# A change to a kernel

A Trainium2 kernel in raw Bass. Each change is traced through the code before it is run; then its result is given, and at the end why.

## The inputs

The reference program's inputs, by name, type and shape:

~~~text
L0_attn_a_x: float32 [8, 512, 128]
L0_attn_a_w_qkv: float32 [384, 128]
L0_attn_a_b_qkv: float32 [384]
L0_attn_a_w_out: float32 [128, 128]
L0_attn_a_b_out: float32 [128]
L0_attn_b_Wq: float32 [128, 128]
L0_attn_b_Wk: float32 [128, 128]
L0_attn_b_Wv: float32 [128, 128]
L0_attn_b_Wo: float32 [128, 128]
L0_ffn_w_gate: int32 [384, 128]
L0_ffn_w_up: int32 [384, 128]
L0_ffn_w_down: int32 [128, 384]
~~~

## The kernel

This version passes the check below. Parts that the changes do not touch are left out, as marked.

~~~python
import math
from contextlib import ExitStack
import concourse.bass as bass
from concourse import mybir
ALU = mybir.AluOpType
ACT = mybir.ActivationFunctionType
F32 = mybir.dt.float32
BF16 = mybir.dt.bfloat16
I32 = mybir.dt.int32
AX_X = mybir.AxisListType.X
P = 128
EPS = 1e-5
NEG = -1e30
QSCALE = 8.0 ** -0.5
CLIP = 1e-8
LOG_CLIP = math.log(CLIP)
DMA = 16
def hybrid_block(nc, x, w_qkv, b_qkv, w_out, b_out, wq_b, wk_b, wv_b, wo_b, w_gate, w_up, w_down, out):
    B, T, D = x.shape
    H, HD = 16, D // 16
    NT = T // P
    FC = w_gate.shape[0] // P
    RATIO = min(8, max(1, T // 64))
    L = T // RATIO
    GPT = P // RATIO
    HH = min(128, int(T * 0.1))
    NK = L + HH
    assert D == P and T == 512 and NK <= P
    Q_PART = (0, 0, 1, 1, 0, 2)
    K_PART = (0, 1, 0, 1, 2, 0)
    NPAIR = len(Q_PART)
    AL = 4
    A_SC = AL + NPAIR * HD
    A_MX = A_SC + 3
    B_SC = NPAIR * HD
    B_MX = B_SC + 3
    HF = P // 2
    H2 = H // 2
    FIRST_TILES = (((0, None),), ((1, None),), ((0, 3), (0, 1)), ((1, 3), (1, 1)), ((0, 2), (1, 2)))
    NF = len(FIRST_TILES)
    TILES = (((0, 0),), ((1, 0), (3, T - P)), ((2, 0),))
    WIDTH = (T, T, T - 2 * P)
    SHARE = (1, 1, 2)
    with ExitStack() as ctx:
        def sb(name, shape, dt=F32):
            return ctx.enter_context(nc.sbuf_tensor(name, shape, dt))
        def sem(name):
            return ctx.enter_context(nc.semaphore(name))
        bank = [ctx.enter_context(nc.psum_tensor(f"bank{i}", [P, 512], F32)) for i in range(8)]
# ... lines 50 to 84 left out
        XN = (0, 1, 1, 1)
        qf = sb("qf", [P, 2, T])
        rest = sb("rest", [P, 2, T])
        part = sb("part", [P, 2, 3, T], BF16)
# ... lines 89 to 129 left out
        NE = 8
        E = setup[:, :].rearrange("p (n t) -> p n t", n=NE)
        alibi = setup[0:1, 22 * P:].bitcast(BF16).rearrange("p (a t) -> p a t", a=AL + 1)
        NS = 4
# ... lines 134 to 136 left out
        Z = [sb(f"Z{s}", [P, H, NT]) for s in range(2)]
# ... lines 138 to 160 left out
        part_dram = [nc.dram_tensor(f"part_dram{s}", [B, P, 2, 3, T], BF16, kind="Internal").ap() for s in range(2)]
        x2_dram = nc.dram_tensor("x2_dram", [B, T, D], F32, kind="Internal").ap()
        nm_dram = [nc.dram_tensor(f"nm_dram{s}", [B, H, 3, T], BF16, kind="Internal").ap() for s in range(2)]
        kcp_dram = nc.dram_tensor("kcp_dram", [B, P, 3, NK], BF16, kind="Internal").ap()
# ... lines 165 to 180 left out
        s_kd = sem("small_key_parts_in_dram")
        s_pd = [sem(f"parts_in_dram{s}") for s in range(2)]
        s_stack = [[sem(f"stacks_loaded{s}_half{f}") for f in range(2)] for s in range(2)]
        s_nd = [sem(f"maxima_in_dram{s}") for s in range(2)]
# ... lines 185 to 191 left out
        s_hi = [sem(f"high_and_mid_parts{s}") for s in range(2)]
        s_rest = [sem(f"rests_and_low_parts{s}") for s in range(2)]
        s_nm = sem("causal_maxima_joined")
        s_ma = [sem(f"maxima_act_parts{s}") for s in range(2)]
# ... lines 196 to 230 left out
        def stack_rows(st_, j, base):
            return st_[base + j * HD:base + (j + 1) * HD, :, :]
# ... lines 233 to 259 left out
                    sp.dma_start(kst[0][A_SC + r:A_SC + r + 1, :, :], ones_row).then_inc(s_rows, DMA)
                    sp.dma_start(kcst[B_SC + r:B_SC + r + 1, :, :],
                                 alibi[:, AL:AL + 1, 0:NK].broadcast_to([1, H, NK])).then_inc(s_rows, DMA)
            @block.gpsimd
            def _(pool):
                pool.memset(identf[:, :], 0.0)
                pool.memset(onesf[:, :], 1.0)
                pool.memset(maskw[:, :, :], 0.0)
                pool.memset(maskr[:, :, :], 0.0)
                pool.memset(tri[:, :], 1.0)
                pool.memset(neghalf[:, :], -0.5)
                pool.memset(eps[:, :], EPS)
                pool.memset(vA[:, :, :, :], 1.0)
                pool.memset(vsm[:, :, :], 1.0)
                pool.memset(alibi[:, AL:AL + 1, :], 1.0)
                pool.memset(group[:, :, :], 1.0).then_inc(s_const, 1)
                pool.wait_ge(s_const, 1)
                pool.affine_select(out=identf[:, :], in_=identf[:, :], compare_op=ALU.not_equal, fill=1.0, base=0,
                                   pattern=[[-1, P]], channel_multiplier=1)
                pool.affine_select(out=maskw[:, 0, 1:HF], in_=maskw[:, 0, 1:HF], compare_op=ALU.not_equal, fill=1.0,
                                   base=-1, pattern=[[-1, HF - 1]], channel_multiplier=1)
                pool.affine_select(out=maskw[:, 0, HF:P], in_=maskw[:, 0, HF:P], compare_op=ALU.not_equal, fill=1.0,
                                   base=0, pattern=[[0, HF]], channel_multiplier=1)
                pool.affine_select(out=maskw[:, 1, HF:P], in_=maskw[:, 1, HF:P], compare_op=ALU.not_equal, fill=1.0,
                                   base=0, pattern=[[-1, HF]], channel_multiplier=1)
                pool.affine_select(out=maskw[:, 2, 0:HF], in_=maskw[:, 2, 0:HF], compare_op=ALU.not_equal, fill=1.0,
                                   base=0, pattern=[[-1, HF]], channel_multiplier=1)
                pool.affine_select(out=maskw[:, 3, HF:P - 1], in_=maskw[:, 3, HF:P - 1], compare_op=ALU.not_equal,
                                   fill=1.0, base=0, pattern=[[-1, HF - 1]], channel_multiplier=1)
                pool.affine_select(out=maskw[:, 3, 0:HF], in_=maskw[:, 3, 0:HF], compare_op=ALU.not_equal, fill=1.0,
                                   base=1 - HF, pattern=[[0, HF]], channel_multiplier=1)
                pool.affine_select(out=maskr[:, 1, :], in_=maskr[:, 1, :], compare_op=ALU.is_ge, fill=NEG, base=0,
                                   pattern=[[1, HF]], channel_multiplier=-1)
                pool.affine_select(out=maskr[:, 2, :], in_=maskr[:, 2, :], compare_op=ALU.is_ge, fill=NEG, base=0,
                                   pattern=[[-1, HF]], channel_multiplier=1)
                pool.affine_select(out=maskr[:, 0, :], in_=maskr[:, 0, :], compare_op=ALU.is_ge, fill=NEG, base=0,
                                   pattern=[[1, HF]], channel_multiplier=-1)
                pool.affine_select(out=maskr[:, 3, :], in_=maskr[:, 3, :], compare_op=ALU.is_ge, fill=NEG, base=0,
                                   pattern=[[-1, HF]], channel_multiplier=1).then_inc(s_const, 1)
                pool.wait_ge(s_const, 2)
                pool.affine_select(out=maskr[:, 0, :], in_=maskr[:, 0, :], compare_op=ALU.not_equal, fill=NEG, base=0,
                                   pattern=[[0, HF]], channel_multiplier=1)
                pool.affine_select(out=maskr[:, 3, :], in_=maskr[:, 3, :], compare_op=ALU.not_equal, fill=NEG,
                                   base=1 - HF, pattern=[[0, HF]], channel_multiplier=1)
                pool.affine_select(out=tri[:, :], in_=tri[:, :], compare_op=ALU.is_gt, fill=0.0, base=0,
                                   pattern=[[-1, P]], channel_multiplier=1)
                pool.affine_select(out=group[:, :, :], in_=group[:, :, :], compare_op=ALU.is_ge, fill=0.0, base=0,
                                   pattern=[[P, NT], [-RATIO, L]], channel_multiplier=1).then_inc(s_const, 1)
                pool.wait_ge(s_const, 3)
                pool.affine_select(out=group[:, :, :], in_=group[:, :, :], compare_op=ALU.is_ge, fill=0.0,
                                   base=RATIO - 1, pattern=[[-P, NT], [RATIO, L]], channel_multiplier=-1)
                pool.iota(iota_i[:, :], pattern=[[1, HH]], base=0, channel_multiplier=0)
                pool.iota(alibi_i[:, 0, :], pattern=[[-256, T // 256], [0, 256]], base=0, channel_multiplier=0)
                pool.iota(alibi_i[:, 1, :], pattern=[[0, T // 256], [-1, 256]], base=0, channel_multiplier=0)
                pool.iota(alibi_i[:, 2, :], pattern=[[256, T // 256], [0, 256]], base=0, channel_multiplier=0)
                pool.iota(alibi_i[:, 3, :], pattern=[[0, T // 256], [1, 256]], base=0, channel_multiplier=0
                          ).then_inc(s_const, 1)
            @block.scalar
            def _(act):
                act.preload_act_table_set("natural_log_exp_and_others")
                for n, dst in enumerate((wqkvT[:, 0:P], wqkvT[:, P:2 * P], wqkvT[:, 2 * P:3 * P], woutT[:, :])):
                    act.wait_ge(s_wtr, n + 1)
                    act.activation(dst, bank[n][:, 0:P], ACT.Copy).then_inc(s_wev, 1)
                for i, w in enumerate((wgT, wuT, wdT)):
                    for c in range(FC):
                        n = 4 + i * FC + c
                        act.wait_ge(s_wtr, n + 1)
                        act.activation(w[:, c, :], bank[n % 8][:, 0:P], ACT.Copy).then_inc(s_wev, 1)
            @block.vector
            def _(dve):
                dve.memset(quads[:, :], 0.0).then_inc(s_cdve, 1)
                dve.wait_ge(s_cdve, 1)
                for q in range(NT):
                    last = dve.memset(quads[32 * q:32 * q + 1, :], 1.0)
                last.then_inc(s_cdve, 1)
                dve.wait_ge(s_const, 4)
                dve.tensor_copy(iota_f[:, :], iota_i[:, :]).then_inc(s_cdve, 1)
                dve.tensor_copy(alibi[:, 0:AL, :], alibi_i[:, :, :]).then_inc(s_cdve, 1)
                dve.wait_ge(s_w, 14 * DMA)
                dve.memset(bank[5][:, :], 0.0)
                dve.memset(bank[6][:, :], 0.0)
                dve.tensor_scalar(bqs[:, :], bqk[:, 0:1], QSCALE, None, ALU.mult).then_inc(s_cdve, 1)
                dve.tensor_scalar(wfp[:, :, :], wint[:, :, :], 1.0 / 127.0, None, ALU.mult).then_inc(s_wfp, 1)
            @block.tensor
            def _(pe):
                pe.wait_ge(s_const, 4)
                pe.wait_ge(s_w, 14 * DMA)
                for n in range(4):
                    pe.transpose(bank[n][:, 0:P], wload[:, n, :], identf[:, :]).then_inc(s_wtr, 1)
                pe.wait_ge(s_wfp, 1)
                for i in range(3):
                    for c in range(FC):
                        n = 4 + i * FC + c
                        if n >= 8:
                            pe.wait_ge(s_wev, n - 7)
                        pe.transpose(bank[n % 8][:, 0:P], wfp[:, i, c * P:(c + 1) * P], identf[:, :]).then_inc(s_wtr, 1)
                pe.wait_ge(s_wev, 4 + 3 * FC)
        RING = (bank[0], bank[1])
        INFL = bank[6]
        RN = len(RING)
        QROWS = 32
        HPQ = P // QROWS
        NG = H // HPQ
        NMAIN = NT * H
        INFL_LAG = 5
        LEAD = 1
        STT_LAG = 2
        N1 = NF * H2
        GANG = [(c, j) for c in range(3) for j in range(0, HPQ, SHARE[c])]
        G2 = len(GANG)
        N2 = G2 * NG
        CHUNK_END = [max(i for i, (e, _) in enumerate(GANG) if e == c) for c in range(3)]
        FIRST = 52
        FRONT = -1000
        HEAD_START = 10
        X_LOAD = FRONT - 62
        P_STATS = FRONT - 39
        P_TURN = FRONT - 34
        P_Q, P_K = FRONT - 32, FRONT - 28
        P_STORE = FRONT - 22
        P_HALF = (FRONT - 12, FRONT + 8)
        P_V = 24
        A1_AT = FRONT
        A_JOIN = (FRONT + 21, FRONT + 41)
        A_TMAX = (FRONT + 23, FRONT + 43)
        A_ROWS = (FRONT + 27, FRONT + 47)
        FRONT_END = FRONT + 60
        A2_AT = (31, 41, 51, 61)
        WEIGH = tuple(A2_AT[g] + (6, 10, 12)[c] for g in range(NG) for c in range(3))
        X_AGAIN = 47
        XBO = 58
        A_OUT, A_PROJ, A_STATS, A_LNT = 79, 82, 84, 89
        A_GATE, A_UP, A_DOWN = (91, 93, 95), (97, 99, 101), 104
        F_STATS, F_LNT = 106, 111
        F_Q, F_K, F_KTOK, F_VTOK = 113, 115, 117, 119
        F_STORE = 120
        F_HALF = (122, 130)
        C_SQ = (120, 122)
        C_N2 = 123
        C_NT = (137, 148)
        C_WT, C_KW, C_SUM = 170, 176, 180
        M_AT = 128
        M_END = M_AT + NMAIN
        R_COL, R_ROW, R_PICK = M_END + 6, M_END + 10, M_END + 17
        K_PARTS = R_PICK + 2
        K_LOAD = 221
        S_QLOAD = (223,) * (B - 1) + (M_END + 4,)
        V_PLACE = 228
        S1_AT = 232
        S_TMAX = 250
        S_ROWS = 254
        S2_AT = tuple(263 + 6 * g for g in range(NG))
        S_X2 = 292
        S_OUT, S_PROJ, S_STATS, S_LNT = 294, 300, 307, 313
        S_GATE, S_UP, S_DOWN = (315, 317, 319), (321, 323, 325), 328
        S_STORE = 330
        SLOTS = FIRST + NMAIN * (B - 1) + S_STORE + 2
        LATE = B - 3
        ALONE = ((0, 0), (1, 0), (2, 0), (3, B - 1))
        def slot(b, a):
            if a < FRONT_END:
                a -= FRONT + (0 if b else HEAD_START)
            elif b == B - 3 and a >= S2_AT[0]:
                a = S2_AT[0] + 2 + (a - S2_AT[0]) // 2 if a < S_OUT else a - 10
            elif b == B - 2 and V_PLACE - 4 <= a < S_OUT:
                a = (V_PLACE - 4 + (a - V_PLACE + 4) // 4 if a < S1_AT else V_PLACE - 2 + (a - S1_AT) // 2
                     if a < S_TMAX - 2 else a - 14 if a < S_ROWS + 1 else 241 + (a - S_ROWS) // 2 if a < S2_AT[0]
                     else 246 + (a - S2_AT[0]) // 2)
            elif b == B - 2 and a >= S_OUT:
                a -= 12
            return FIRST + NMAIN * b + a
        LEAVE = tuple(a + 13 for a in A2_AT), tuple(a + 7 for a in S2_AT)
        TURN = tuple(a + 15 for a in A2_AT), tuple(a + 9 for a in S2_AT)
        OUT_AT, PROJ_AT = (A_OUT, S_OUT), (A_PROJ, S_PROJ)
        GATE, UP, DOWN = (A_GATE, S_GATE), (A_UP, S_UP), (A_DOWN, S_DOWN)
        STATS, LN_TURN = (P_STATS, A_STATS, F_STATS, S_STATS), (P_TURN, A_LNT, F_LNT, S_LNT)
        uses = []
        def use(k, b, a, *name):
            uses.append(((slot(b, a), b, a), k, name))
        for b in range(B):
            for u in range(4):
                use(None, b, LN_TURN[u], "ln", u, b)
            for c in range(2):
                use(None, b, (P_Q, P_K)[c], "qk", 0, c, b)
                use(None, b, (F_Q, F_K)[c], "qk", 1, c, b)
                use(None, b, (F_KTOK, F_VTOK)[c], "tok", c, b)
                use(None, b, C_NT[c], "norm", c, b)
                use(None, b, A_TMAX[c], "tmax", 0, c, b)
            use(None, b, P_V, "v", b)
            use(None, b, S_TMAX, "tmax", 1, 0, b)
            for u in range(N1):
                use((3, 0)[u % 2] if b < 2 else 3, b, A1_AT + u, "a1", b, u)
            for u in range(N2):
                a = A2_AT[u // G2] + u % G2
                use((4, 1)[u % 2] if slot(b, a) < FIRST + M_AT - 4 else 4, b, a, "a2", b, u)
            for h in range(H):
                use((3, 4)[h % 2] if b >= LATE else 3, b, S1_AT + h, "s1", b, h)
                use((3, 4)[h % 2] if b >= LATE else 4, b, S2_AT[h // HPQ] + h % HPQ, "s2", b, h)
            for g in range(NG):
                use(5, b, WEIGH[3 * g], "heads", 0, g, b)
                use(5, b, S2_AT[g] + 6, "heads", 1, g, b)
            for k in range(2):
                for g in range(NG):
                    use(None, b, TURN[k][g], "turn", k, g, b)
                use(None, b, OUT_AT[k], "out", k, b)
                use(None, b, PROJ_AT[k], "proj", k, b)
                for c in range(FC):
                    use(None, b, GATE[k][c], "gate", k, c, b)
                    use(None, b, UP[k][c], "up", k, c, b)
                use(None, b, DOWN[k], "down", k, b)
            use(None, b, C_WT, "wt", b)
            use(None, b, C_SUM, "sum", b)
            use(None, b, R_COL, "col", b)
            use(None, b, R_ROW, "row", b)
            use(None, b, R_PICK, "pick", b)
        uses.sort(key=lambda e: e[0])
        place, when = {}, {}
        written = {k: 0 for k in range(8)}
        others = 0
        for moment, k, name in uses:
            if k is None:
                k = (7, 2)[others % 2]
                others += 1
            place[name] = (k, written[k])
            when[name] = moment
            written[k] += 1
        def at(*name):
            return place[name][0]
        def count(*name):
            return place[name][1] + 1
        def last_before(name_, *kinds):
            found = [name for moment, _, name in uses if moment < when[name_] and name[:len(name) - 1] in kinds]
            return found[-1] if found else None
        def ahead(b, mine, theirs):
            return sum((slot(v, theirs), v, theirs) < (slot(b, mine), b, mine) for v in range(B))
        def gang_tile(u):
            c, j = GANG[u % G2]
            return u // G2, c, range(j, j + SHARE[c])
        def half_heads(f):
            return slice(f * H2, (f + 1) * H2)
        def small_room(b, h):
            return pT[:, h % HPQ, 0:T] if b >= LATE and h // HPQ % 2 else p2[h % HPQ][:, :]
        steps_of = {g: [] for g in range(SLOTS + 1)}
        for b in range(B):
            for a in (*range(X_LOAD, FRONT_END), *range(P_V, S_STORE + 2)):
                if slot(b, a) >= 0:
                    steps_of[slot(b, a)].append((b, a))
        def own_slots(g):
            return sorted(steps_of[g])
        def main_tile(g):
            n = g - FIRST - M_AT
            return (n // NMAIN, n % NMAIN // NT, n % NT, n) if 0 <= n < NMAIN * B else None
        with nc.Block() as block:
            @block.sync
            def _(sp):
                def load_half(k, b, f, base):
                    src = part_dram[k][b]
                    for i, (stk, parts) in enumerate(((qst[k], Q_PART), (kst[k], K_PART))):
                        for j, pt in enumerate(parts):
                            sp.dma_start(stack_rows(stk, j, base)[:, half_heads(f), :],
                                         src[f * HF:(f + 1) * HF, i, pt, :].rearrange("(h d) t -> d h t", d=HD)
                                         ).then_inc(s_stack[k][f], DMA)
                for g in range(SLOTS):
                    for b, a in own_slots(g):
                        if a == X_LOAD and b:
                            sp.wait_ge(s_xn[0], 2 * b)
                            sp.dma_start(xs0[:, :, :], x[b].rearrange("(t p) d -> p t d", p=P)).then_inc(s_xin, DMA)
                        if a == P_STORE:
                            sp.wait_ge(s_hi[0], 4 * (b + 1))
                            sp.wait_ge(s_rest[0], 4 * (b + 1))
                            sp.dma_start(part_dram[0][b], part[:, :, :, :]).then_inc(s_pd[0], DMA)
                            sp.wait_ge(s_pd[0], DMA * (b + 1))
                        if a in P_HALF:
                            f = P_HALF.index(a)
                            if b:
                                other = "a2", b - 1, N2 // 2 * (f + 1) - 1
                                sp.wait_ge(s_full[at(*other)], count(*other))
                            load_half(0, b, f, AL)
                        if a in A_ROWS:
                            f = A_ROWS.index(a)
                            i = 2 * b + f
                            sp.wait_ge(s_mp[0], 2 * (i + 1))
                            sp.dma_start(nm_dram[0][b][half_heads(f)], nmp[0][0:H2, :, :]).then_inc(s_nd[0], DMA)
                            sp.wait_ge(s_nd[0], DMA * (i + 1))
                            sp.dma_start(qst[0][A_SC:A_SC + 3, half_heads(f), :],
# ... lines 545 to 555 left out
                        if a == F_STORE:
                            sp.wait_ge(s_hi[1], 4 * (b + 1))
                            sp.wait_ge(s_rest[1], 4 * (b + 1))
                            sp.dma_start(part_dram[1][b], part[:, :, :, :]).then_inc(s_pd[1], DMA)
                            sp.wait_ge(s_pd[1], DMA * (b + 1))
                        if a in F_HALF:
                            f = F_HALF.index(a)
# ... lines 563 to 589 left out
                                         ).then_inc(s_mrow[1], DMA)
                        if a == S_X2:
                            if b:
                                sp.wait_ge(s_out, DMA * b)
                            sp.wait_ge(s_x2st, DMA * (b + 1))
                            sp.dma_start(xs3[:, :, :], x2_dram[b].rearrange("(t p) d -> p t d", p=P)
                                         ).then_inc(s_x2ld, DMA)
                        if a == S_STORE:
                            sp.wait_ge(s_free[at("down", 1, b)], count("down", 1, b))
                            sp.dma_start(out[b].rearrange("(t p) d -> p t d", p=P), xs3[:, :, :]).then_inc(s_out, DMA)
                sp.wait_ge(s_out, DMA * B)
            @block.gpsimd
            def _(pool):
                def inverse_root(u, b):
                    pool.wait_ge(s_mv[u], b + 1)
                    pool.tensor_tensor(ve[u][:, :], mv[u][:, :, 1], eps[:, :], ALU.add).then_inc(s_ve[u], 1)
                    pool.wait_ge(s_ve[u], b + 1)
                    pool.tensor_tensor(rstd[u][:, :], ve[u][:, :], neghalf[:, :], ALU.pow).then_inc(s_rs[u], 1)
                def normalise(u, b, half):
                    pool.wait_ge(s_rs[u], b + 1)
                    other = last_before(("ln", u, b), *(("ln", v) for v in range(4)))
                    if half == 0 and other:
                        pool.wait_ge(s_full[at(*other)], count(*other))
                    for t in (2 * half, 2 * half + 1):
                        last = pool.tensor_scalar(xn[:, t, :], xs[u][:, t, :], mv[u][:, t, 0:1], rstd[u][:, t:t + 1],
                                                  ALU.subtract, ALU.mult)
                    last.then_inc(s_xn[u], 1)
                def rest_of(k, c, b):
                    pool.wait_ge(s_hi[k], 4 * b + 2 * c + 1)
                    pool.tensor_tensor(rest[:, c, :], qf[:, c, :], part[:, c, 0, :], ALU.subtract
                                       ).then_inc(s_rest[k], 1)
                def low_of(k, c, b):
                    pool.wait_ge(s_hi[k], 4 * b + 2 * c + 2)
                    pool.tensor_tensor(part[:, c, 2, :], rest[:, c, :], part[:, c, 1, :], ALU.subtract
                                       ).then_inc(s_rest[k], 1)
                def max_rest(k, i, rows):
                    pool.wait_ge(s_ma[k], 2 * i + 1)
                    pool.tensor_tensor(nmr[0:rows, :], nmf[0:rows, :], nmp[k][0:rows, 0, :], ALU.subtract
                                       ).then_inc(s_mp[k], 1)
                def max_low(k, i, rows):
                    pool.wait_ge(s_ma[k], 2 * i + 2)
                    pool.tensor_tensor(nmp[k][0:rows, 2, :], nmr[0:rows, :], nmp[k][0:rows, 1, :], ALU.subtract
                                       ).then_inc(s_mp[k], 1)
                for g in range(SLOTS):
                    m = main_tile(g)
                    if m:
                        mb, h, t, n = m
                        pool.wait_ge(s_bz, n + 1)
                        pool.tensor_tensor(thr[mb % 2][:, h, t:t + 1], nmB[mb % 2][:, h, t:t + 1],
                                           lnZ[mb % 2][:, h, t:t + 1], ALU.subtract).then_inc(s_bt, 1)
                    for b, a in own_slots(g):
                        for u in range(4):
                            if a == STATS[u] + 1:
                                inverse_root(u, b)
                            for half in range(2):
                                if a == STATS[u] + 2 + half and (u, b) not in ALONE:
                                    normalise(u, b, half)
                        for k in range(2):
                            for c in range(2):
                                if a == ((P_Q, P_K), (F_Q, F_K))[k][c] + 4:
                                    low_of(k, c, b)
                            for c in range(2):
                                if a == ((P_Q, P_K), (F_Q, F_K))[k][c] + 2:
                                    rest_of(k, c, b)
                        for c in range(2):
                            if a == C_SQ[c]:
                                pool.wait_ge(s_free[at("tok", c, b)], count("tok", c, b))
                                pool.tensor_tensor(kw[:, c, :, :], ktok[b % 2][:, c, :, :], ktok[b % 2][:, c, :, :],
                                                   ALU.mult).then_inc(s_sq, 1)
                        for k in range(2):
                            for c in range(FC):
                                if a == GATE[k][c] + 4:
                                    pool.wait_ge(s_sg[k], FC * b + c + 1)
                                    pool.wait_ge(s_free[at("gate", k, c, b)], count("gate", k, c, b))
                                    pool.tensor_tensor(gated[:, c, :], gated[:, c, :], sigm[:, c, :], ALU.mult
                                                       ).then_inc(s_sil[k], 1)
                        for half in range(2):
                            if a == XBO + half:
                                pool.wait_ge(s_xres, DMA * (b + 1))
                                for t in (2 * half, 2 * half + 1):
                                    last = pool.tensor_tensor(xs1[:, t, :], xs1[:, t, :], bo[:, :], ALU.add)
                                last.then_inc(s_xbo, 1)
                        for f in range(2):
                            if a == A_TMAX[f] + 2:
                                max_rest(0, 2 * b + f, H2)
                            if a == A_TMAX[f] + 4:
                                max_low(0, 2 * b + f, H2)
                        if a == K_PARTS + 1:
                            pool.wait_ge(s_ka, 2 * b + 1)
                            pool.tensor_tensor(krest[:, :], kcat[b % 2][:, :], kcp[:, 0, :], ALU.subtract
                                               ).then_inc(s_kp, 1)
                        if a == K_PARTS + 3:
                            pool.wait_ge(s_ka, 2 * b + 2)
                            pool.tensor_tensor(kcp[:, 2, :], krest[:, :], kcp[:, 1, :], ALU.subtract).then_inc(s_kp, 1)
                        if a == S_TMAX + 2:
                            max_rest(1, b, H)
                        if a == S_TMAX + 4:
                            max_low(1, b, H)
            @block.scalar
            def _(act):
                def out_of(dst, src, *name):
                    act.wait_ge(s_full[at(*name)], count(*name))
                    act.activation(dst, src, ACT.Copy).then_inc(s_free[at(*name)], 1)
                def turned(u, b):
                    kinds = (("v",),) if u == 0 else (("up", 0, FC - 1), ("tok", 1), ("up", 1, FC - 1))
                    other = last_before(("ln", u, b), *kinds)
                    if other:
                        act.wait_ge(s_full[at(*other)], count(*other))
                    out_of(xnT[XN[u]][:, :], bank[at("ln", u, b)][:, :], "ln", u, b)
                def qk(k, c, b):
                    bk = at("qk", k, c, b)
                    act.wait_ge(s_full[bk], count("qk", k, c, b))
                    mine, theirs = ((P_Q, F_Q), (F_Q, P_Q))[k]
                    if c == 0 and ahead(b, mine, theirs):
                        act.wait_ge(s_rest[1 - k], 4 * ahead(b, mine, theirs))
                    if k == 0:
                        act.activation(qf[:, c, :], bank[bk][:, :], ACT.Identity,
                                       bias=bqk[:, 1:2] if c else bqs[:, 0:1], scale=1.0 if c else QSCALE
                                       ).then_inc(s_free[bk], 1)
                    else:
                        act.activation(qf[:, c, :], bank[bk][:, :], ACT.Copy, scale=1.0 if c else QSCALE
                                       ).then_inc(s_free[bk], 1)
                    act.wait_ge(s_free[bk], count("qk", k, c, b))
                    if c == 0 and ahead(b, mine, theirs):
                        act.wait_ge(s_pd[1 - k], DMA * ahead(b, mine, theirs))
                    act.activation(part[:, c, 0, :], qf[:, c, :], ACT.Copy).then_inc(s_hi[k], 1)
                def mid(k, c, b):
                    act.wait_ge(s_rest[k], 4 * b + 2 * c + 1)
                    act.activation(part[:, c, 1, :], rest[:, c, :], ACT.Copy).then_inc(s_hi[k], 1)
                def max_high(k, f, b, rows):
                    bk, i = at("tmax", k, f, b), b if k else 2 * b + f
                    act.wait_ge(s_full[bk], count("tmax", k, f, b))
                    mine = S_TMAX if k else A_TMAX[f]
                    causal = i if k == 0 else sum(ahead(b, mine, theirs) for theirs in A_TMAX)
                    small = i if k else ahead(b, mine, S_TMAX)
                    if causal:
                        act.wait_ge(s_mp[0], 2 * causal)
                    if small:
                        act.wait_ge(s_mp[1], 2 * small)
                    if i:
                        act.wait_ge(s_nd[k], DMA * i)
                    act.activation(nmf[0:rows, :], bank[bk][0:rows, :], ACT.Copy).then_inc(s_free[bk], 1)
                    act.wait_ge(s_free[bk], count("tmax", k, f, b))
                    act.activation(nmp[k][0:rows, 0, :], nmf[0:rows, :], ACT.Copy).then_inc(s_ma[k], 1)
                def max_mid(k, i, rows):
                    act.wait_ge(s_mp[k], 2 * i + 1)
                    act.activation(nmp[k][0:rows, 1, :], nmr[0:rows, :], ACT.Copy).then_inc(s_ma[k], 1)
                def leave(k, g, b):
                    act.wait_ge(s_pv[k], NG * b + g + 1 if k else 3 * (NG * b + g + 1))
                    other = last_before(("turn", k, g, b), *(("turn", v, j) for v in range(2) for j in range(NG)))
                    if other:
                        act.wait_ge(s_full[at(*other)], count(*other))
                    act.activation(ov[:, :], bank[5][:, :], ACT.Copy).then_inc(s_free[5], 1)
                def minus_gate(k, c, b):
                    act.wait_ge(s_free[at("gate", k, c, b)], count("gate", k, c, b))
                    act.activation(sigm[:, c, :], gated[:, c, :], ACT.Exp, scale=-1.0).then_inc(s_eg[k], 1)
                def sigmoid(k, c, b):
                    act.wait_ge(s_eg[k], FC * b + c + 1)
                    act.activation(sigm[:, c, :], sigm[:, c, :], ACT.Ln, bias=onesf[:, 0:1]).then_inc(s_lg[k], 1)
                    act.wait_ge(s_lg[k], FC * b + c + 1)
                    act.activation(sigm[:, c, :], sigm[:, c, :], ACT.Exp, scale=-1.0).then_inc(s_sg[k], 1)
                for g in range(SLOTS):
                    now = own_slots(g)
                    for b, a in now:
                        for u in range(N2):
                            if a == A2_AT[u // G2] + u % G2 + 1:
                                gang, c, js = gang_tile(u)
                                if NG * b + gang:
                                    act.wait_ge(s_pv[0], 3 * (NG * b + gang - 1) + c + 1)
                                bk = at("a2", b, u)
                                act.wait_ge(s_full[bk], count("a2", b, u))
                                act.activation(pT[:, js[0]:js[0] + len(js), c * T:c * T + WIDTH[c]],
                                               bank[bk][:, :].rearrange("p (j q) -> p j q", j=len(js)),
                                               ACT.Exp).then_inc(s_free[bk], 1)
                        for h in range(H):
                            if a == S2_AT[h // HPQ] + h % HPQ + 1:
                                gone = NG * b + (max(0, h // HPQ - 1) if b >= LATE else h // HPQ)
                                if gone:
                                    act.wait_ge(s_pv[1], gone)
                                if b == LATE and h == HPQ:
                                    act.wait_ge(s_pv[0], 3 * NG * B)
                                bk = at("s2", b, h)
                                act.wait_ge(s_full[bk], count("s2", b, h))
                                act.activation(small_room(b, h)[0:NK, :], bank[bk][0:NK, :], ACT.Exp
                                               ).then_inc(s_free[bk], 1)
                        for k in range(2):
                            for j in range(NG):
                                if a == LEAVE[k][j]:
                                    leave(k, j, b)
                    m = main_tile(g)
                    if m:
                        mb, h, t, n = m
                        act.wait_ge(s_bm, n + 1)
                        if n >= NE:
                            act.wait_ge(s_bn, n - NE + 1)
                            act.wait_ge(s_bi, (n - NE) // NT + 1)
                        act.activation(E[:, n % NE, :], negs[n % NS][:, :], ACT.Exp, scale=-1.0,
                                       bias=nmB[mb % 2][:, h, t:t + 1],
                                       accum_out=Z[mb % 2][:, h, t:t + 1]).then_inc(s_be, 1)
                        act.wait_ge(s_be, n + 1)
                        act.activation(lnZ[mb % 2][:, h, t:t + 1], Z[mb % 2][:, h, t:t + 1], ACT.Ln, scale=CLIP
                                       ).then_inc(s_bz, 1)
                    for b, a in now:
                        for u in range(4):
                            if a == LN_TURN[u] + 1:
                                turned(u, b)
                        for k in range(2):
                            for c in range(2):
                                if a == ((P_Q, P_K), (F_Q, F_K))[k][c] + 3:
                                    mid(k, c, b)
                            for c in range(2):
                                if a == ((P_Q, P_K), (F_Q, F_K))[k][c] + 1:
                                    qk(k, c, b)
                        for f in range(2):
                            if a == A_TMAX[f] + 1:
                                max_high(0, f, b, H2)
                            if a == A_TMAX[f] + 3:
                                max_mid(0, 2 * b + f, H2)
                        if a == S_TMAX + 1:
                            max_high(1, 0, b, H)
                        if a == S_TMAX + 3:
                            max_mid(1, b, H)
                        for k in range(2):
                            if a == OUT_AT[k] + 1:
                                other = last_before(("out", k, b), ("proj", 0), ("proj", 1))
                                if other:
                                    act.wait_ge(s_full[at(*other)], count(*other))
                                out_of(oT[:, :], bank[at("out", k, b)][:, :], "out", k, b)
                            for c in range(FC):
                                if a == GATE[k][c] + 2:
                                    minus_gate(k, c, b)
# ... lines 821 to 866 left out
            def _(dve):
                def stats(u, b):
                    for t in range(NT):
                        last = dve.bn_stats(st[u][:, t, :], xs[u][:, t, :])
                    last.then_inc(s_st[u], 1)
                    dve.wait_ge(s_st[u], b + 1)
                    for t in range(NT):
                        last = dve.bn_aggr(mv[u][:, t, :], st[u][:, t, :])
                    last.then_inc(s_mv[u], 1)
                def normalise(u, b):
                    dve.wait_ge(s_rs[u], b + 1)
                    other = last_before(("ln", u, b), *(("ln", v) for v in range(4)))
                    if other:
                        dve.wait_ge(s_full[at(*other)], count(*other))
                    for t in range(NT):
                        last = dve.tensor_scalar(xn[:, t, :], xs[u][:, t, :], mv[u][:, t, 0:1], rstd[u][:, t:t + 1],
                                                 ALU.subtract, ALU.mult)
                    last.then_inc(s_xn[u], 2)
                def causal_maxima(b, u):
# ... lines 886 to 889 left out
                    if blocks[0][1] is None:
                        last = dve.tensor_reduce(nm[0][:, :, h], bank[bk][:, :].rearrange("p (t k) -> p t k", t=NT), AX_X,
                                                 ALU.max, negate=True)
                    elif blocks[0][1] == blocks[1][1]:
                        last = dve.tensor_reduce(nml[:, 2, h:h + 2], bank[bk][:, :].rearrange("p (j k) -> p j k", j=2), AX_X,
                                                 ALU.max, negate=True)
# ... lines 896 to 899 left out
                def small_maxima(b, h):
                    bk = at("s1", b, h)
                    dve.wait_ge(s_full[bk], count("s1", b, h))
                    dve.tensor_reduce(nm[1][:, :, h], bank[bk][:, 0:NT * NK].rearrange("p (t k) -> p t k", t=NT), AX_X,
                                      ALU.max, negate=True).then_inc(s_free[bk], 1)
                def norm_four(k, g, b):
# ... lines 906 to 913 left out
                    other = last_before(("turn", k, g, b), ("out", 0), ("out", 1))
                    if g == 0 and other:
                        dve.wait_ge(s_full[at(*other)], count(*other))
                    dve.tensor_tensor(
# ... lines 918 to 921 left out
                def residual(dst, *name):
                    bk = at(*name)
                    dve.wait_ge(s_full[bk], count(*name))
                    dve.tensor_tensor(dst[:, :, :].rearrange("p t d -> p (t d)"), bank[bk][:, :],
                                      dst[:, :, :].rearrange("p t d -> p (t d)"), ALU.add).then_inc(s_free[bk], 1)
                def gate(k, c, b):
                    bk = at("gate", k, c, b)
                    dve.wait_ge(s_full[bk], count("gate", k, c, b))
                    other = last_before(("gate", k, c, b), ("down", 0), ("down", 1))
                    if c == 0 and other:
                        dve.wait_ge(s_full[at(*other)], count(*other))
                    dve.tensor_scalar(gated[:, c, :], bank[bk][:, :], -85.0, None, ALU.max).then_inc(s_free[bk], 1)
                def hidden(k, c, b):
                    bk = at("up", k, c, b)
                    dve.wait_ge(s_full[bk], count("up", k, c, b))
                    dve.wait_ge(s_sil[k], FC * b + c + 1)
                    dve.tensor_tensor(gated[:, c, :], bank[bk][:, :], gated[:, c, :], ALU.mult).then_inc(s_free[bk], 1)
                def entropy(mb, h, t, n):
                    if n:
                        dve.wait_ge(s_bn, n)
                    dve.wait_ge(s_bt, n + 1)
                    dve.scalar_tensor_tensor(out=junk[:, :], in0=negs[n % NS][:, :], scalar=thr[mb % 2][:, h, t:t + 1],
                                             in1=E[:, n % NE, :], op0=ALU.min, op1=ALU.mult,
                                             accum_out=acc[mb % 2][:, h, t:t + 1]).then_inc(s_bn, 1)
# ... lines 946 to 959 left out
                def importance(b):
                    bk = at("col", b)
                    dve.wait_ge(s_full[bk], count("col", b))
                    dve.wait_ge(s_imp, 4 * (b + 1))
                    dve.tensor_tensor(imp[:, :], own[:, :], bank[bk][:, 0:NT], ALU.add).then_inc(s_free[bk], 1)
                def diagonals(b):
                    dve.wait_ge(s_free[at("col", b)], count("col", b))
                    for t in range(NT):
                        last = dve.tensor_scalar(diag[:, t, :], identf[:, :], imp[:, t:t + 1], None, ALU.mult)
                    last.then_inc(s_dg, 1)
# ... lines 970 to 985 left out
                def select(b):
                    dve.wait_ge(s_free[at("row", b)], count("row", b))
                    dve.tensor_tensor(rank2[:, :], cnt[:, 0, :], cnt[:, 1, :], ALU.add).then_inc(s_cnt, 1)
                    dve.wait_ge(s_cnt, 2 * b + 1)
                    dve.tensor_tensor(rank[:, :], rank2[:, :], cnt[:, 2, :], ALU.add).then_inc(s_cnt, 1)
                    dve.wait_ge(s_cnt, 2 * b + 2)
                    for t in range(NT):
                        last = dve.tensor_scalar(sel[:, t, :], iota_f[:, :], rank[:, t:t + 1], None, ALU.is_equal)
                    last.then_inc(s_sel, 1)
                def picked(b):
                    bk = at("pick", b)
                    dve.wait_ge(s_full[bk], count("pick", b))
                    dve.tensor_copy(kcat[b % 2][:, L:NK], bank[bk][:, 0:HH])
                    dve.tensor_copy(vcat[b % 2][L:NK, :, :], bank[bk][L:NK, P:2 * P].rearrange("p (h d) -> p h d", d=HD)
                                    ).then_inc(s_free[bk], 1)
                def norms(b):
                    dve.wait_ge(s_root, 2 * (b + 1))
                    dve.reciprocal(nrec[:, :, :, :], nroot[:, :, :, :]).then_inc(s_newton, 1)
                    dve.wait_ge(s_newton, 2 * b + 1)
                    dve.scalar_tensor_tensor(out=nquot[:, :, :, :], in0=n2[:, :, :, :], scalar=0.5,
                                             in1=nrec[:, :, :, :], op0=ALU.mult, op1=ALU.mult).then_inc(s_newton, 1)
                    dve.wait_ge(s_newton, 2 * b + 2)
                    dve.scalar_tensor_tensor(out=nrm[:, :, :, :], in0=nroot[:, :, :, :], scalar=0.5,
                                             in1=nquot[:, :, :, :], op0=ALU.mult, op1=ALU.add).then_inc(s_nrm, 1)
# ... lines 1010 to 1024 left out
                for g in range(SLOTS + 1):
# ... lines 1026 to 1047 left out
                    before = main_tile(g - 1)
                    if before and before[2] == NT - 1:
                        mb, h, t, n = before
                        dve.wait_ge(s_be, n + 1)
                        dve.reciprocal(rz[mb % 2][:, h, :], Z[mb % 2][:, h, :]).then_inc(s_brz, 1)
                    for b, a in now:
# ... lines 1054 to 1076 left out
                        for u in range(4):
                            if a == STATS[u]:
                                stats(u, b)
                            if a == STATS[u] + 2 and (u, b) in ALONE:
                                normalise(u, b)
                        if a == P_V + 1:
                            bk = at("v", b)
                            dve.wait_ge(s_full[bk], count("v", b))
# ... lines 1085 to 1137 left out
            def _(pe):
                def claim(*name):
                    k, before = place[name]
                    if before:
                        pe.wait_ge(s_free[k], before)
                    return bank[k]
                def ln(u, b):
                    ps = claim("ln", u, b)
                    pe.wait_ge(s_xn[u], 2 * (b + 1))
                    for t in range(NT):
                        last = pe.transpose(ps[:, t * P:(t + 1) * P], xn[:, t, :], identf[:, :])
                    last.then_inc(s_full[at("ln", u, b)], 1)
                def tokens_by(w, u, *name):
                    ps = claim(*name)
                    for t in range(NT):
                        last = pe.matmul(ps[:, t * P:(t + 1) * P], xnT[XN[u]][:, t * P:(t + 1) * P], w,
                                         start=True, stop=True)
                    last.then_inc(s_full[at(*name)], 1)
                def features_by(w, u, *name):
                    ps = claim(*name)
                    pe.wait_ge(s_free[at("ln", u, name[-1])], count("ln", u, name[-1]))
                    pe.matmul(ps[:, :], w, xnT[XN[u]][:, :], start=True, stop=True).then_inc(s_full[at(*name)], 1)
                def causal_scores(b, u):
                    ps = claim("a1", b, u)
                    if b == 0 and u == 0:
                        pe.wait_ge(s_rows, (2 * AL + 6) * DMA)
                    if u in (0, N1 // 2):
# ... lines 1165 to 1183 left out
                def transpose_max(k, f, b, heads):
                    ps = claim("tmax", k, f, b)
                    for t in range(NT):
                        last = pe.transpose(ps[0:heads.stop - heads.start, t * P:(t + 1) * P], nm[k][:, t, heads],
                                            identf[:, :])
                    last.then_inc(s_full[at("tmax", k, f, b)], 1)
# ... lines 1190 to 1224 left out
                def turn_heads(k, g, b):
                    ps = claim("turn", k, g, b)
                    pe.wait_ge(s_free[5], count("heads", k, g, b))
                    for t in range(NT):
                        last = pe.transpose(ps[:, t * P:(t + 1) * P], ov[:, t * P:(t + 1) * P], identf[:, :])
                    last.then_inc(s_full[at("turn", k, g, b)], 1)
                def small_weigh(b, g):
                    claim("heads", 1, g, b)
                    end = "s2", b, HPQ * g + HPQ - 1
                    pe.wait_ge(s_free[at(*end)], count(*end))
                    if g == 0:
                        pe.wait_ge(s_vs, b + 1)
                    for j in range(HPQ):
                        last = pe.matmul(bank[5][QROWS * j:QROWS * j + HD + 1, :], vsm[0:NK, HPQ * g + j, :],
                                         small_room(b, HPQ * g + j)[0:NK, :], start=True, stop=True)
                    last.then_inc(s_pv[1], 1)
                def full_scores(mb, h, t, n):
                    if n >= RN:
                        pe.wait_ge(s_bm, n - RN + 1)
                    else:
                        pe.wait_ge(s_free[n], written[n])
                    if t == 0 and h % H2 == 0:
                        pe.wait_ge(s_stack[1][h // H2], 2 * NPAIR * DMA * (mb + 1))
                    pe.matmul(RING[n % RN][:, :], qst[1][0:B_SC, h, t * P:(t + 1) * P],
                              kst[1][0:B_SC, h, :], start=True, stop=True).then_inc(s_bs, 1)
                def influence(mb, h):
                    if h == 0 and mb:
                        pe.wait_ge(s_icp, mb)
                    pe.wait_ge(s_brz, H * mb + h + 1)
                    for t in range(NT):
                        last = pe.matmul(INFL[QROWS * t:QROWS * t + 1, :], rz[mb % 2][:, h, t:t + 1],
                                         E[:, (NT * h + t) % NE, :], start=(h == 0), stop=(h == H - 1))
                    last.then_inc(s_bi, 1)
                def transpose_out(k, b):
                    ps = claim("out", k, b)
                    pe.wait_ge(s_free[at("turn", k, NG - 1, b)], count("turn", k, NG - 1, b))
                    for t in range(NT):
                        last = pe.transpose(ps[:, t * P:(t + 1) * P], o[:, t, :], identf[:, :])
                    last.then_inc(s_full[at("out", k, b)], 1)
                def project_out(k, b, w):
                    ps = claim("proj", k, b)
                    pe.wait_ge(s_free[at("out", k, b)], count("out", k, b))
                    for t in range(NT):
                        last = pe.matmul(ps[:, t * P:(t + 1) * P], oT[:, t * P:(t + 1) * P], w, start=True, stop=True)
                    last.then_inc(s_full[at("proj", k, b)], 1)
                def down(k, b):
                    ps = claim("down", k, b)
                    pe.wait_ge(s_free[at("up", k, FC - 1, b)], count("up", k, FC - 1, b))
                    for t in range(NT):
                        for c in range(FC):
                            last = pe.matmul(ps[:, t * P:(t + 1) * P], gated[:, c, t * P:(t + 1) * P],
                                             wdT[:, c, :], start=(c == 0), stop=(c == FC - 1))
                    last.then_inc(s_full[at("down", k, b)], 1)
                def small_scores(b, h):
                    ps = claim("s1", b, h)
                    if h == 0:
                        pe.wait_ge(s_kc, NPAIR * DMA * (b + 1))
                        pe.wait_ge(s_qsm, NPAIR * DMA * (b + 1))
                    for t in range(NT):
                        last = pe.matmul(ps[:, t * NK:(t + 1) * NK], qsm[0:B_SC, h, t * P:(t + 1) * P],
                                         kcst[0:B_SC, h, :], start=True, stop=True)
                    last.then_inc(s_full[at("s1", b, h)], 1)
                def small_minus_max(b, h):
                    ps = claim("s2", b, h)
                    if h == 0:
                        pe.wait_ge(s_mrow[1], DMA * (b + 1))
                    pe.matmul(ps[0:NK, :], kcst[0:B_MX, h, :], qsm[0:B_MX, h, :], start=True, stop=True
                              ).then_inc(s_full[at("s2", b, h)], 1)
# ... lines 1293 to 1307 left out
                for g in range(SLOTS):
# ... lines 1309 to 1312 left out
                    for b, a in now:
# ... lines 1314 to 1316 left out
                        for c in range(2):
# ... lines 1318 to 1321 left out
                            if a == (F_KTOK, F_VTOK)[c]:
                                tokens_by(wqb[:, 1 + c, :], 2, "tok", c, b)
                        if a == P_V:
                            tokens_by(wqkvT[:, 2 * P:3 * P], 0, "v", b)
                        if a in A_TMAX:
# ... lines 1327 to 1389 left out
                    n = g - FIRST - M_AT - INFL_LAG
                    if n >= 0 and n % NT == 0 and n // NMAIN < B:
                        influence(n // NMAIN, n % NMAIN // NT)
                    for b, a in now:
# ... lines 1394 to 1411 left out
_INS = ['L0_attn_a_x', 'L0_attn_a_w_qkv', 'L0_attn_a_b_qkv', 'L0_attn_a_w_out', 'L0_attn_a_b_out',
        'L0_attn_b_Wq', 'L0_attn_b_Wk', 'L0_attn_b_Wv', 'L0_attn_b_Wo',
        'L0_ffn_w_gate', 'L0_ffn_w_up', 'L0_ffn_w_down']
_OUTS = [((8, 512, 128), 'float32')]
def kernel(**inputs):
# ... lines 1417 to 1422 left out
    for name in _INS:
        a = _np.ascontiguousarray(inputs[name])
        arrays[f"in_{name}_dram"] = a
        args.append(nc.dram_tensor(f"in_{name}_dram", a.shape, _mybir.dt.from_np(a.dtype), kind="ExternalInput").ap())
    for i, (shape, dtype) in enumerate(_OUTS):
        dt = _mybir.dt.from_np(_np.dtype(dtype))
        args.append(nc.dram_tensor(f"out_{i}_dram", shape, dt, kind="ExternalOutput").ap())
# ... lines 1430 to 1434 left out
~~~

## The check

Each version is built for the chip and then run in the instruction-level simulator with its race detector on. The run must end, and the outputs must be finite and agree with the reference within bounds. A version can fail by a data race, a semaphore race, a deadlock, NaN or inf, wrong values, a read of memory that it has not written, or a refusal by the build. The simulator fills memory that was never written with NaN and refuses most reads of bytes that still belong to an earlier tile.

## Change 1, to the kernel above

~~~diff
--- before.py
+++ after.py
@@ -372,7 +372,7 @@
         FIRST = 52
         FRONT = -1000
         HEAD_START = 10
-        X_LOAD = FRONT - 62
+        X_LOAD = FRONT - 43
         P_STATS = FRONT - 39
         P_TURN = FRONT - 34
         P_Q, P_K = FRONT - 32, FRONT - 28
@@ -415,9 +415,15 @@
         S_STORE = 330
         SLOTS = FIRST + NMAIN * (B - 1) + S_STORE + 2
         LATE = B - 3
-        ALONE = ((0, 0), (1, 0), (2, 0), (3, B - 1))
+        ALONE = ((0, 0), (0, 1), (1, 0), (2, 0), (3, B - 1))
         def slot(b, a):
-            if a < FRONT_END:
+            if b == 0 and P_V <= a <= P_V + 1:
+                a -= 58
+            elif b == 1 and a < P_STORE:
+                a -= FRONT + 56
+            elif b == 1 and a < P_HALF[0]:
+                a -= FRONT + 35
+            elif a < FRONT_END:
                 a -= FRONT + (0 if b else HEAD_START)
             elif b == B - 3 and a >= S2_AT[0]:
                 a = S2_AT[0] + 2 + (a - S2_AT[0]) // 2 if a < S_OUT else a - 10
@@ -425,8 +431,6 @@
                 a = (V_PLACE - 4 + (a - V_PLACE + 4) // 4 if a < S1_AT else V_PLACE - 2 + (a - S1_AT) // 2
                      if a < S_TMAX - 2 else a - 14 if a < S_ROWS + 1 else 241 + (a - S_ROWS) // 2 if a < S2_AT[0]
                      else 246 + (a - S2_AT[0]) // 2)
-            elif b == B - 2 and a >= S_OUT:
-                a -= 12
             return FIRST + NMAIN * b + a
         LEAVE = tuple(a + 13 for a in A2_AT), tuple(a + 7 for a in S2_AT)
         TURN = tuple(a + 15 for a in A2_AT), tuple(a + 9 for a in S2_AT)
@@ -702,6 +706,9 @@
                     mine, theirs = ((P_Q, F_Q), (F_Q, P_Q))[k]
                     if c == 0 and ahead(b, mine, theirs):
                         act.wait_ge(s_rest[1 - k], 4 * ahead(b, mine, theirs))
+                    if k == 0 and b == 1 and c == 0:
+                        act.wait_ge(s_rest[0], 4 * b)
+                        act.wait_ge(s_pd[0], DMA * b)
                     if k == 0:
                         act.activation(qf[:, c, :], bank[bk][:, :], ACT.Identity,
                                        bias=bqk[:, 1:2] if c else bqs[:, 0:1], scale=1.0 if c else QSCALE
~~~

### Trace

1. The hunks in order.
 - `X_LOAD` becomes `FRONT - 43`: the `xs0` reload on the SP queue, `s_xin`, `s_xn[0]`.
 - `ALONE` gains `(0, 1)`: the writer of `xn` for u=0, b=1 becomes VectorE instead of GpSimd.
 - `slot`: batch 0's `P_V`, `P_V + 1` move by -58. Batch 1's front moves in two pieces. This touches banks 7/2, `xnT[0]`, `qf`, `rest`, `part`, `s_hi[0]`, `s_rest[0]`, `s_pd[0]`.
 - `slot`: the `a -= 12` for b=6, a >= `S_OUT` goes. This touches `o`, `oT`, `xs3`, `gated`, `sigm`, `s_out`.
 - `qk` on ScalarE gains waits on `s_rest[0]` and `s_pd[0]` for k=0, b=1, c=0.

2. Slots. B=8, NMAIN=64, FIRST=52.
 - Batch 0 front is a+1042: stats 3, ln 8, qk 10 and 14, store 20, halves 30 and 50, a1 from 42, tmax 65 and 85.
 - Batch 0 v was at 76 and is now at 24-58+52 = 18, with its copy at 19.
 - Batch 1, a < -1022, is a+1060: load 17, stats 21, ln 26, Q 28, K 32, last low part 36.
 - Batch 1 from -1022 to -1013 is a+1081: store 59. Halves stay at 104 and 124, a1 at 116, v at 140.
 - Batch 2 keeps ln 146, Q 148, store 158; its load is at 137 and stats at 141.

3. X_LOAD. `range(X_LOAD, FRONT_END)` now begins at -1043, which still includes `P_STATS` = -1039. The load of batch 1 waits `s_xn[0]` >= 2, produced by VectorE's normalise(0,0) at slot 5, `last.then_inc(s_xn[u], 2)`. Every read of `xs0` for batch 0 precedes that increment on VectorE. Batch 2's load at 137 waits for 4, met at slot 23. SP meets the load at 17 before the store at 20, and neither depends on a later slot. The VectorE wait on `s_xin` lies in left-out lines. Whether it is keyed to `P_STATS` cannot be seen; the printed `stats` call is keyed to `STATS[u]`, four slots after the load in every batch.

4. Who normalises (0,1)? GpSimd skips it by `(u, b) not in ALONE`; VectorE takes it at `STATS[u] + 2`, slot 23. GpSimd still runs `inverse_root` at 22. `s_xn[0]` gets 2 either way, so PE's `2 * (b + 1)` = 4 is met. `xn` overwrite: `last_before(("ln", 0, 1), ...)` is ("ln",0,0), and VectorE waits its `s_full`. The next writer is normalise(1,0) on VectorE at 138, which waits ln(0,1). Then GpSimd at 143 waits ln(1,0), slot 141. `rstd[0]` is rewritten by GpSimd after `s_mv[0]` >= 2, an increment on VectorE after normalise(0,0); the load's `s_xn[0]` wait is in that path too. That closes it.

5. Can VectorE hang at slot 23? It needs `s_rs[0]` >= 2 from GpSimd 22, which needs `s_mv[0]` from VectorE 21. GpSimd's prior work is low_of at 18, which needs ScalarE's mid at 17. There is no cycle.

6. v of batch 0 at 18. It reads `xnT[0]` and `tokens_by` has no wait of its own. PE has already passed `features_by` at slot 10, with `pe.wait_ge(s_free[at("ln", u, name[-1])], ...)`, so `xnT[0]` is written. Non-fixed uses in order: ln 8 bank 7, Q 10 bank 2, K 14 bank 7, v 18 bank 2, ln 26 bank 7, Q 28 bank 2, K 32 bank 7. PE claims in that order and no two of these share a slot. v claims bank 2 after `s_free[2]` >= 1 from ScalarE's Q evacuation at 11; VectorE frees it to 2 at 19; Q(1) waits for 2. The reader writes V data for batch 0, whose first use is after a2 starts at 83. The setup fill of `vA` ends in the earlier block, and VectorE also waited `s_const` 4 there.

7. Does turned(0,1) at 27 destroy `xnT[0]` before v(0) reads it? With v at 76 it would have, but v is at 18. The `("v",)` search finds ("v",0), and ScalarE waits `s_full[2]` >= 2. The batch-0 Q and K reads come earlier on PE, whose matmuls complete in program order. In the other direction, v(1) at 140 still needs batch 1's `xnT[0]`; the next overwrite is turned(0,2) at 147, which waits ("v",1). Held from 27 to 147, safe.

8. `qf` and `part` for batch 1. ScalarE's qk(0,0,1) at 29 overwrites both. `ahead(1, P_Q, F_Q)` is 0, since F_Q(0) = 165, so the old waits give nothing. The new ones ask `s_rest[0]` >= 4 (rest and low for both c) and `s_pd[0]` >= 16 (SP store at slot 20, full increment). So GpSimd's reads and the DMA's read of `part` are over before c=0 starts, and c=1 follows on the same engine. GpSimd's low part for batch 1 is behind `s_hi[0]` >= 6, after those waits. `rest[:, 0, :]`: mid(0,0,0) is done, since low_of waited on it.

9. Semaphore values. While ScalarE waits for `s_pd[0]` >= 16, can batch 1's store add to it? That store needs `s_hi[0]` >= 8, and counts above 4 come after the wait. `s_rest[0]` beyond 4 likewise needs `s_hi[0]` >= 5. Neither threshold can be met by a foreign increment.

10. Batch 1's store at 59 and `part` reuse afterwards. `s_hi[0]` and `s_rest[0]` reach 8 by slot 36. SP then waits 32 itself before A_ROWS at 69, so nothing stalls for good. Next writer of `part`: qk(0,0,2) at 149, for which `ahead` is again 0 and the new wait does not apply (b == 1 only). Is it ordered after the store of batch 1? SP waits `s_pd[0]` >= 32, then issues the halves at 104, PE's batch-1 scores need those stacks (the exact wait in causal_scores is left out), VectorE reduces them, tmax(0,0,1) goes to bank 7/2 at 139, and ScalarE waits its `s_full` at 140. This chain stands before 149 and its slots from the halves at 104 on were not moved. F_Q(0) at 165 counts P_Q of 0, 1, 2 = 3 and waits `s_pd[0]` >= 48; store(2) is at 158. Consistent.

11. The removed `a -= 12`, b=6, base 436. out 730, proj 736, stats 743, ln 749, gate 751/753/755, up 757/759/761, down 764, store 766. `S_X2` of b=6 stays at 436+260 = 696, after b=5's store at 692. b=7's `S_X2` is at 792, after 766, and waits `s_out` >= 112. `o` is filled by b=6 turns ending 695; b=7's small turns begin at 772, after out at 730. tmax(1,0,7) at 750 falls between ln and gate in a slot of its own, so bank 7/2 order on PE matches the sorted list. `gated` and `sigm`: b=7's second feed-forward starts at 815. Nothing overlaps.

12. Weighing. The riskiest new access is ScalarE's write of `qf` and `part` for batch 1 at slot 29, closed by `act.wait_ge(s_pd[0], DMA * b)` with its `s_rest[0]` companion. Next is the overwrite of `xnT[0]` at 27, closed by moving v(0) to 18 and the ("v",) wait. The open remainder is the unseen `s_xin` wait and the unseen causal_scores stack wait. The printed lines show no fault, so the forecast is a pass.

Verdict before the run: it passes the check (chance of passing: 87 in 100).

### Result

The version passed the check.

## Why change 1 passed

A near version failed with a data race:

~~~text
RaceCondition: Single-core race (core 0)
WRITE(part) without proper synchronization with prior op READ(part) that updates parts_in_dram0 to 16, but this WRITE only waited on parts_in_dram0 >= 0. The prior op is SDMA packets on HWDGE queue of SP (qSPDynamicHW) engines 0,1,2,3,4,5,6,7,8,9,10,11,12,13,14,15 (#30 on engine 0).
Prior Instruction I-237 :  SP DMACopy wait:S[rests_and_low_parts0]>=4 out=[dt.bfloat16@part_dram0_set:[[3072, 128], [1, 3072]]] in=[dt.bfloat16@part_set:[[3072, 128], [1, 3072]]] queue=qSPDynamicHW mode=Copy oob_is_err=True cce_op=AluOpType.bypass single_packet=False ant_dge_precooked=True  update:S[parts_in_dram0]+=16
[cut]
~~~

From that version to this one:

~~~diff
--- before.py
+++ after.py
@@ -707,4 +707,7 @@
                     if c == 0 and ahead(b, mine, theirs):
                         act.wait_ge(s_rest[1 - k], 4 * ahead(b, mine, theirs))
+                    if k == 0 and b == 1 and c == 0:
+                        act.wait_ge(s_rest[0], 4 * b)
+                        act.wait_ge(s_pd[0], DMA * b)
                     if k == 0:
                         act.activation(qf[:, c, :], bank[bk][:, :], ACT.Identity,
~~~

The likeliest break was ScalarE's rewrite of `part` for batch 1. The new `slot` branch puts `P_Q` of batch 1 at slot 28, so the write follows at 29, while SP issues batch 0's `part_dram[0]` store at 20. `ahead(1, P_Q, F_Q)` is 0 because `F_Q` of batch 0 is at 165, so the older waits emit nothing. The added `act.wait_ge(s_pd[0], DMA * b)` asks for 16, the store's full increment. Its companion asks `s_rest[0]` >= 4, all four GpSimd subtractions of batch 0.

The near version lacks exactly these lines. Its message names a WRITE of `part` that "only waited on parts_in_dram0 >= 0" against I-237, the SP copy that reads `part` and adds 16. The writing instruction is cut off; it is likely `act.activation(part[:, c, 0, :], ...)` with c=0. A version with only the `s_rest[0]` wait was not run.

Before the change `P_Q` of batch 1 stood at 84, after the first of the batch 0 maxima, which ScalarE takes from slot 66. Those depend on stacks that SP loads only after its own `s_pd[0]` wait; the score wait on the stacks is likely, since that line is left out.

The deciding rule is the Trainium skill's DMA page: only the full 16 means the DMA is done, and issue on a queue is not completion.

On a chip. No chip run of this version is shown, and a pass in the simulator leaves that open.

The trace in hindsight. The forecast was right. Step 8 decided it: `ahead` is 0 and the two added waits cover GpSimd's reads and the store's read; step 9 correctly shows that no later increment can meet either threshold. The near run confirms the hazard of step 8.

One false step: step 3, "four slots after the load in every batch". Batch 0 has no load in the loop: its `X_LOAD` would be slot -1 and `if a == X_LOAD and b` excludes it. The gap of four holds for the later batches, such as 17 to 21 and 137 to 141.

Step 3 left the `s_xin` wait open and step 10 rested on the left-out stack wait in `causal_scores`. The pass settles both for the simulator only.

To carry over. When a schedule change moves one batch's write of a shared buffer nearer to the previous batch's DMA store of it, recompute every wait whose count comes from slot order, and check that the writer still waits for that store's full increment of 16, itself or through a chain of waits on other engines as in step 10.
